# A change to a kernel

A Trainium2 kernel in Tile for eight cores. Each change is traced through the code before it is run; then its result is given, and at the end why.

## The inputs

From the reference program:

~~~python
kernel_name = 'mk_flamingo_gated_d1_seqx_r8_662c69'
~~~

The reference program's inputs, by name, type and shape, before any split over the cores:

~~~text
x: bfloat16 [16, 128, 256]
ctx_2048: bfloat16 [16, 128, 256]
g_xattn: bfloat16 [1]
g_ffn: bfloat16 [1]
L0_xattn_Wq: bfloat16 [256, 256]
L0_xattn_bq: bfloat16 [256]
L0_xattn_Wkv: bfloat16 [256, 512]
L0_xattn_bkv: bfloat16 [512]
L0_xattn_Wp: bfloat16 [256, 256]
L0_xattn_bp: bfloat16 [256]
L0_ffn_router_w: bfloat16 [32, 256]
L0_ffn_expert_bias: bfloat16 [32]
L0_ffn_gate_w: bfloat16 [32, 128, 256]
L0_ffn_up_w: bfloat16 [32, 128, 256]
L0_ffn_down_w: bfloat16 [32, 256, 128]
L0_ffn_shared_gate_w: bfloat16 [128, 256]
L0_ffn_shared_up_w: bfloat16 [128, 256]
L0_ffn_shared_down_w: bfloat16 [256, 128]
~~~

## The kernel

This version passes the check below.

~~~python
import math
import concourse.bass as bass
from concourse import mybir
from concourse.masks import make_identity
F32 = mybir.dt.float32
F16 = mybir.dt.float16
BF = mybir.dt.bfloat16
AF = mybir.ActivationFunctionType
ALU = mybir.AluOpType
AX = mybir.AxisListType
ALLC = ("core_a", "core_b", "hbm")
MAGIC = 12582912.0
LN255 = math.log(255.0)
LN255_HI = 5.5390625
GROUPS = [list(range(8))]
def input_shard_spec():
    return {
        "x": (ALLC, None, None),
        "ctx_2048": (ALLC, None, None),
        "L0_ffn_gate_w": (ALLC, None, None),
        "L0_ffn_up_w": (ALLC, None, None),
        "L0_ffn_down_w": (ALLC, None, None),
    }
def kernel(tc, ins, outs):
    nc = tc.nc
    V, S, G, T = nc.vector, nc.scalar, nc.gpsimd, nc.tensor
    out = outs[0]
    ins = {k: v[:] for k, v in ins.items()}
    with tc.sbuf_pool(name="cst", bufs=1) as cst, tc.sbuf_pool(name="wk", bufs=1) as wk:
        ms = tc.manual_schedule()
        ms.__enter__()
        pk_cm = tc.sbuf_pool(name="pk", bufs=1)
        pk = pk_cm.__enter__()
        ctx_sb = pk.tile([128, 2, 256], BF, name="ctx_sb")
        x_sb = cst.tile([128, 2, 256], BF, name="x_sb")
        wq = pk.tile([128, 2, 256], BF, name="wq")
        wkv = pk.tile([128, 2, 512], BF, name="wkv")
        wp = cst.tile([128, 4, 256], BF, name="wp")
        brow = cst.tile([1, 1024], BF, name="brow")
        gg = cst.tile([128, 2], BF, name="gg")
        rw = cst.tile([32, 256], BF, name="rw")
        eb = cst.tile([1, 32], BF, name="eb")
        wge = pk.tile([128, 5, 256], BF, name="wge")
        wue = pk.tile([128, 5, 256], BF, name="wue")
        wde = pk.tile([128, 5, 2, 128], BF, name="wde")
        nc.sync.dma_start(out=ctx_sb[:], in_=ins["ctx_2048"].rearrange("t p c -> p t c"))
        nc.scalar.dma_start(out=wkv[:], in_=ins["L0_xattn_Wkv"].rearrange("(k p) n -> p k n", p=128))
        nc.sync.dma_start(out=brow[0:1, 0:512], in_=ins["L0_xattn_bkv"][None, :])
        nc.scalar.dma_start(out=x_sb[:], in_=ins["x"].rearrange("t p c -> p t c"))
        nc.sync.dma_start(out=wq[:], in_=ins["L0_xattn_Wq"].rearrange("(k p) n -> p k n", p=128))
        nc.scalar.dma_start(out=wge[:, 0:4, :], in_=ins["L0_ffn_gate_w"].rearrange("e i d -> i e d"))
        nc.sync.dma_start(out=brow[0:1, 512:768], in_=ins["L0_xattn_bq"][None, :])
        nc.scalar.dma_start(out=wue[:, 0:4, :], in_=ins["L0_ffn_up_w"].rearrange("e i d -> i e d"))
        for e in range(4):
            nc.sync.dma_start(out=wde[:, e, :, :], in_=ins["L0_ffn_down_w"][e].rearrange("(b p) i -> p b i", p=128))
        nc.sync.dma_start(out=wge[:, 4, :], in_=ins["L0_ffn_shared_gate_w"])
        nc.sync.dma_start(out=wue[:, 4, :], in_=ins["L0_ffn_shared_up_w"])
        nc.sync.dma_start(out=wde[:, 4, :, :], in_=ins["L0_ffn_shared_down_w"].rearrange("(b p) i -> p b i", p=128))
        nc.sync.dma_start(out=rw[:], in_=ins["L0_ffn_router_w"])
        nc.sync.dma_start(out=eb[:], in_=ins["L0_ffn_expert_bias"][None, :])
        nc.sync.dma_start(out=gg[:, 0:1], in_=ins["g_xattn"][None, :].to_broadcast([128, 1]))
        nc.sync.dma_start(out=gg[:, 1:2], in_=ins["g_ffn"][None, :].to_broadcast([128, 1]))
        nc.sync.dma_start(out=brow[0:1, 768:1024], in_=ins["L0_xattn_bp"][None, :])
        idb = cst.tile([128, 128], BF, name="idb")
        idh = cst.tile([128, 128], F16, name="idh")
        make_identity(nc, idb[:])
        ones_b = cst.tile([128, 128], BF, name="ones_b")
        V.memset(ones_b[:], 1.0)
        ones_r = cst.tile([1, 256], BF, name="ones_r")
        V.memset(ones_r[:], 1.0)
        ones_f = cst.tile([128, 32], F32, name="ones_f")
        V.memset(ones_f[:], 1.0)
        neg1024 = cst.tile([128, 1], F16, name="neg1024")
        V.memset(neg1024[:], -1024.0)
        eps5 = cst.tile([128, 1], F32, name="eps5")
        V.memset(eps5[:], 1e-5)
        kstA = pk.tile([128, 2, 16, 32], F16, name="kstA")
        kstB = pk.tile([128, 2, 16, 32], F16, name="kstB")
        qst1 = pk.tile([128, 2, 16, 32], F16, name="qst1")
        qstA = pk.tile([128, 2, 16, 32], F16, name="qstA")
        qstB = cst.tile([128, 2, 16, 32], F16, name="qstB")
        wvp = pk.tile([128, 2, 16, 32], BF, name="wvp")
        bvp = pk.tile([1, 16, 32], BF, name="bvp")
        V.memset(kstB[:], 0.0)
        V.memset(kstB[:, :, :, 16:20], 1.0)
        G.memset(bvp[:], 0.0)
        G.memset(wvp[:], 0.0)
        V.memset(wp[:], 0.0)
        for j in range(4):
            nc.sync.dma_start(
                out=wp[32 * j : 32 * j + 16, :, :],
                in_=ins["L0_xattn_Wp"].rearrange("(g j d) n -> j d g n", g=4, j=4)[j],
            )
        ctxT = pk.tile([128, 2, 256], BF, name="ctxT")
        xT = pk.tile([128, 2, 256], BF, name="xT")
        vT = pk.tile([128, 4, 256], F32, name="vT")
        vd = pk.tile([128, 4, 256], F16, name="vd")
        vmine = cst.tile([128, 512], F16, name="vmine")
        vall = cst.tile([128, 8 * 512 + 16], F16, name="vall")
        vm1 = cst.tile([128, 4], F32, name="vm1")
        vm8 = cst.tile([128, 8, 4], F32, name="vm8")
        kmine = [cst.tile([128, 512], F16, name=f"kmine{g}") for g in range(4)]
        k0 = [cst.tile([128, 8, 256], F16, name=f"k0_{i}") for i in range(2)]
        kall = [None] + [cst.tile([128, 8, 512], F16, name=f"kall{g}") for g in range(1, 4)]
        def kpart(g, part):
            return k0[part][:] if g == 0 else kall[g][:, :, part * 256 : part * 256 + 256]
        qT1 = cst.tile([128, 4, 256], F16, name="qT1")
        qTA = cst.tile([128, 4, 256], F16, name="qTA")
        wmine = cst.tile([128, 4 * 768], BF, name="wmine")
        wsh = cst.tile([128, 768], BF, name="wsh")
        wall = cst.tile([128, 8, 4 * 768], BF, name="wall")
        rwT = cst.tile([128, 2, 32], BF, name="rwT")
        wsum = pk.tile([128, 512], F32, name="wsum")
        atH = cst.tile([128, 4, 256], F16, name="atH")
        atL = cst.tile([128, 4, 256], F16, name="atL")
        lsv = cst.tile([128, 4], F32, name="lsv")
        scq = cst.tile([128, 32], F32, name="scq")
        V.memset(vall[:, 4096:4112], 0.0)
        stats = wk.tile([128, 2, 6], F32, name="stats")
        mv = wk.tile([128, 2, 2], F32, name="mv")
        lnv = wk.tile([128, 2], F32, name="lnv")
        rstd = wk.tile([128, 2], F32, name="rstd")
        nmean = wk.tile([128, 2], F32, name="nmean")
        nmr = wk.tile([128, 2], F32, name="nmr")
        cvl = wk.tile([128, 4], F32, name="cvl")
        cv8 = wk.tile([128, 8, 4], F32, name="cv8")
        nmagic = wk.tile([128, 1], F32, name="nmagic")
        tg = cst.tile([128, 2], F32, name="tg")
        vmx = wk.tile([128, 4], F32, name="vmx")
        vrs = wk.tile([128, 4], F32, name="vrs")
        magic = wk.tile([128, 1], F32, name="magic")
        y_sb = [cst.tile([128, 256], BF, name=f"y_sb{t}") for t in range(2)]
        y_all = [cst.tile([128, 8, 256], BF, name=f"y_all{t}") for t in range(2)]
        x2 = [cst.tile([128, 256], F32, name=f"x2_{t}") for t in range(2)]
        hT = [cst.tile([128, 2, 128], F16, name=f"hT{t}") for t in range(2)]
        ebb = cst.tile([128, 32], F32, name="ebb")
        mhalf = cst.tile([128, 1], F32, name="mhalf")
        pbc = [cst.tile([128, 32, 128], F16, name=f"pbc{t}") for t in range(2)]
        pdr = [tc.dram_tile([32, 128], F16, name=f"pdr{t}") for t in range(2)]
        coll = tc.collective(
            replica_groups=GROUPS,
            shared_outs=[vm8[:], cv8[:], vall[:, 0:4096], wall[:]] + [k_[:] for k_ in k0 + kall[1:]] + [y_[:] for y_ in y_all],
            sems=11,
        )
        cc = coll.__enter__()
        def th(t):
            return t.rearrange("p t h d -> p (t h) d")
        def bc16(sc):
            return sc.unsqueeze(2).to_broadcast([128, 32, 16])
        pa_cm = tc.psum_pool(name="pa", bufs=1)
        pa = pa_cm.__enter__()
        def bank(shape, dtype):
            return pa.tile(shape, dtype, name="st", bufs=4)
        def s1_bank(shape, dtype):
            return pa.tile(shape, dtype, name="s1", bufs=3)
        G.tensor_copy(wvp[:, :, :, 0:16], wkv[:, :, 256:512].rearrange("p k (h d) -> p k h d", d=16))
        G.tensor_copy(bvp[0:1, :, 0:16], brow[0:1, 256:512].rearrange("p (h d) -> p h d", d=16))
        S.preload_act_table_set("natural_log_exp_and_others")
        pt = bank([128, 2, 256], BF)
        for k in range(2):
            for t in range(2):
                T.transpose(pt[:, k, t * 128 : t * 128 + 128], ctx_sb[:, t, k * 128 : k * 128 + 128], idb[:])
        V.tensor_copy(ctxT[:], pt[:])
        psk = bank([128, 2, 256], F32)
        for t in range(2):
            for k in range(2):
                T.matmul(psk[:, t, :], ctxT[:, k, t * 128 : t * 128 + 128], wkv[:, k, 0:256], start=(k == 0), stop=False)
            T.matmul(psk[:, t, :], ones_r[0:1, 0:128], brow[0:1, 0:256], start=False, stop=True)
        V.tensor_copy(idh[:], idb[:])
        for t in range(2):
            V.bn_stats(stats[:, t, :], x_sb[:, t, :])
            V.bn_aggr(mv[:, t, :], stats[:, t, :])
        V.tensor_scalar(nmean[:], mv[:, :, 0], -1.0, None, op0=ALU.mult)
        S.activation(lnv[:], mv[:, :, 1], AF.Ln, bias=eps5[:], scale=1.0)
        S.activation(rstd[:], lnv[:], AF.Exp, scale=-0.5)
        ptx = bank([128, 2, 256], BF)
        for k in range(2):
            for t in range(2):
                T.transpose(ptx[:, k, t * 128 : t * 128 + 128], x_sb[:, t, k * 128 : k * 128 + 128], idb[:])
        S.copy(xT[:], ptx[:])
        psw = bank([128, 512], F32)
        for k in range(2):
            T.matmul(psw[:, 0:256], ones_b[:], wq[:, k, :], start=(k == 0), stop=(k == 1))
        T.matmul(psw[:, 256:512], ones_r[0:1, 0:128], brow[0:1, 512:768], start=True, stop=True)
        S.copy(wsum[:], psw[:])
        qc = pk.tile([128, 2, 256], F32, name="qc")
        G.tensor_tensor(nmr[:], nmean[:], rstd[:], op=ALU.mult)
        for t in range(2):
            G.tensor_scalar(qc[:, t, :], wsum[:, 0:256], nmr[:, t : t + 1], 0.0, op0=ALU.mult, op1=ALU.add)
            G.tensor_tensor(qc[:, t, :], qc[:, t, :], wsum[:, 256:512], op=ALU.add)
        psq = bank([128, 2, 256], F32)
        for t in range(2):
            for k in range(2):
                T.matmul(psq[:, t, :], xT[:, k, t * 128 : t * 128 + 128], wq[:, k, :], start=(k == 0), stop=(k == 1))
        psv = [bank([128, 2, 256], F32) for _ in range(2)]
        for g in range(4):
            wv = [wvp[:, k, 4 * g : 4 * g + 4, :].rearrange("p h d -> p (h d)") for k in range(2)]
            for k in range(2):
                T.matmul(psv[g // 2][:, g % 2, :], wv[k], ctxT[:, k, :], start=(k == 0), stop=False)
            T.matmul(
                psv[g // 2][:, g % 2, :],
                bvp[0:1, 4 * g : 4 * g + 4, :].rearrange("p h d -> p (h d)"),
                ones_r[0:1, :],
                start=False,
                stop=True,
            )
        def w_prep(e, mk):
            pw = mk([128, 768], BF)
            for b in range(2):
                T.transpose(pw[:, b * 128 : b * 128 + 128], wge[:, e, b * 128 : b * 128 + 128], idb[:])
                T.transpose(pw[:, 256 + b * 128 : 384 + b * 128], wue[:, e, b * 128 : b * 128 + 128], idb[:])
                T.transpose(pw[:, 512 + b * 128 : 640 + b * 128], wde[:, e, b, :], idb[:])
            dst = wmine[:, e * 768 : e * 768 + 768] if e < 4 else wsh[:]
            S.copy(dst, pw[:])
        def quant_rows(src, tag):
            am = pk.tile([128, 32], F32, name="am" + tag)
            sc = pk.tile([128, 32], F32, name="sc" + tag)
            rs = pk.tile([128, 32], F32, name="rs" + tag)
            t1 = pk.tile([128, 32, 16], F32, name="t1" + tag)
            s3 = src.rearrange("p t (h d) -> p (t h) d", d=16)
            V.tensor_reduce(am[:], s3, op=ALU.max, axis=AX.X, apply_absolute_value=True)
            V.tensor_scalar(sc[:], am[:], 1.0 / 127.0, 1e-8, op0=ALU.mult, op1=ALU.max)
            V.reciprocal(rs[:], sc[:])
            V.tensor_tensor(t1[:], s3, bc16(rs[:]), op=ALU.mult)
            V.tensor_scalar(t1[:], t1[:], MAGIC, MAGIC, op0=ALU.add, op1=ALU.subtract)
            return t1, sc
        t1k, sck = quant_rows(psk[:], "k")
        kd = pk.tile([128, 32, 16], F32, name="kd")
        V.tensor_tensor(kd[:], t1k[:], bc16(sck[:]), op=ALU.mult)
        S.copy(th(kstA[:])[:, :, 0:16], kd[:])
        G.tensor_copy(th(kstB[:])[:, :, 0:16], kd[:])
        qf = pk.tile([128, 2, 256], F32, name="qf")
        def q_bias(t):
            V.scalar_tensor_tensor(qf[:, t, :], psq[:, t, :], rstd[:, t : t + 1], qc[:, t, :], op0=ALU.mult, op1=ALU.add)
        q_bias(0)
        V.tensor_tensor(th(kstA[:])[:, :, 16:32], kd[:], th(kstA[:])[:, :, 0:16], op=ALU.subtract)
        q_bias(1)
        G.memset(qstB[:], 0.0)
        G.memset(qstB[:, :, :, 18], LN255_HI)
        G.memset(qstB[:, :, :, 19], LN255 - LN255_HI)
        G.memset(magic[:], MAGIC)
        G.memset(nmagic[:], -MAGIC)
        def k_piece(g):
            ptk = s1_bank([128, 512], F16) if g == 0 else bank([128, 512], F16)
            for i, st in enumerate((kstA, kstB)):
                for t in range(2):
                    T.transpose(
                        ptk[:, i * 256 + t * 128 : i * 256 + t * 128 + 128],
                        st[:, t, 4 * g : 4 * g + 4, :].rearrange("p h d -> p (h d)"),
                        idh[:],
                    )
            if g == 0:
                for i in range(2):
                    S.copy(kmine[0][:, 256 * i : 256 * i + 256], ptk[:, 256 * i : 256 * i + 256])
                    cc.remote_dma_broadcast_einops(
                        k0[i][:], kmine[0][:, 256 * i : 256 * i + 256], remote_sem=cc.sems[(1, 10)[i]], repeat="R p f -> S p R f"
                    )
                return
            S.copy(kmine[g][:], ptk[:])
            cc.remote_dma_broadcast_einops(kall[g][:], kmine[g][:], remote_sem=cc.sems[1 + g], repeat="R p f -> S p R f")
        k_piece(0)
        w_prep(0, s1_bank)
        t1q, sq_ = quant_rows(qf[:], "q")
        S.copy(th(qst1[:])[:, :, 0:16], t1q[:])
        V.tensor_copy(th(qst1[:])[:, :, 16:32], t1q[:])
        V.tensor_scalar(scq[:], sq_[:], 0.25, None, op0=ALU.mult)
        for j in range(2):
            V.tensor_reduce(vm1[:, 2 * j : 2 * j + 2], psv[j][:], op=ALU.max, axis=AX.X, apply_absolute_value=True)
        cc.remote_dma_broadcast_einops(vm8[:], vm1[:], remote_sem=cc.sems[0], repeat="R p f -> S p R f")
        qd = pk.tile([128, 32, 16], F32, name="qd")
        G.tensor_tensor(qd[:], t1q[:], bc16(scq[:]), op=ALU.mult)
        def q_transposes(st, dst):
            for g0, g1 in ((0, 1), (1, 4)):
                ptq = (s1_bank if g0 == 0 and st is qst1 else bank)([128, (g1 - g0) * 256], F16)
                for g in range(g0, g1):
                    for t in range(2):
                        T.transpose(
                            ptq[:, (g - g0) * 256 + t * 128 : (g - g0) * 256 + t * 128 + 128],
                            st[:, t, 4 * g : 4 * g + 4, :].rearrange("p h d -> p (h d)"),
                            idh[:],
                        )
                S.copy(dst[:, g0:g1, :].rearrange("p g t -> p (g t)"), ptq[:])
        q_transposes(qst1, qT1)
        k_piece(1)
        for j in range(2):
            S.copy(vT[:, 2 * j : 2 * j + 2, :], psv[j][:])
        def q_rest1():
            for h_ in range(2):
                S.copy(th(qstA[:])[:, :, 16 * h_ : 16 * h_ + 16], qd[:])
            G.tensor_tensor(th(qstB[:])[:, :, 0:16], qd[:], th(qstA[:])[:, :, 0:16], op=ALU.subtract)
        def q_rest2():
            q_transposes(qstA, qTA)
        def v_scale():
            cc.wait_inc(cc.sems[0], 16, acquire=[vm8[:]])
            V.tensor_reduce(vmx[:], vm8[:].rearrange("p r c -> p c r"), op=ALU.max, axis=AX.X)
            V.tensor_scalar(vmx[:], vmx[:], 1.0 / 127.0, 1e-8, op0=ALU.mult, op1=ALU.max)
            V.reciprocal(vrs[:], vmx[:])
            for g in range(4):
                G.tensor_scalar(vT[:, g, :], vT[:, g, :], vrs[:, g : g + 1], MAGIC, op0=ALU.mult, op1=ALU.add)
        def v_acc():
            for g in range(4):
                S.activation(vd[:, g, :], vT[:, g, :], AF.Identity, bias=nmagic[:], accum_out=cvl[:, g : g + 1])
            S.activation(lsv[:], vmx[:], AF.Ln)
        def v_send():
            ptv = bank([128, 2, 4, 4, 32], F16)
            for t in range(2):
                for g in range(4):
                    T.transpose(ptv[:, t, g].rearrange("p h d -> p (h d)"), vd[:, g, t * 128 : t * 128 + 128], idh[:])
            S.copy(
                vmine[:].rearrange("p (a d) -> p a d", d=16), ptv[:].rearrange("p t g h d -> p (t g h) d")[:, :, 0:16]
            )
            cc.remote_dma_broadcast_einops(
                vall[:, 0:4096].rearrange("p (r f) -> p r f", r=8), vmine[:], remote_sem=cc.sems[5], repeat="R p f -> S p R f"
            )
            cc.remote_dma_broadcast_einops(cv8[:], cvl[:], remote_sem=cc.sems[9], repeat="R p f -> S p R f")
        def w_send():
            cc.remote_dma_broadcast_einops(wall[:], wmine[:], remote_sem=cc.sems[6], repeat="R p f -> S p R f")
            prw = bank([128, 2, 32], BF)
            for k in range(2):
                T.transpose(prw[:, k, :], rw[:, k * 128 : k * 128 + 128], idb[0:32, 0:32])
            S.copy(rwT[:], prw[:])
        def gates1():
            G.tensor_scalar(tg[:], gg[:], -2.0, 80.0, op0=ALU.mult, op1=ALU.min)
        def gates2():
            S.activation(tg[:], tg[:], AF.Exp)
        def gates3():
            G.tensor_scalar(tg[:], tg[:], 1.0, 1.0, op0=ALU.mult, op1=ALU.add)
        def gates4():
            V.reciprocal(tg[:], tg[:])
            G.tensor_scalar(tg[:], tg[:], 2.0, -1.0, op0=ALU.mult, op1=ALU.add)
        cv = wk.tile([128, 4], F32, name="cv")
        qms, reds, accs, ers = {}, {}, {}, {}
        blocks = [(t, g) for t in range(2) for g in range(4)]
        units = [(t, g, qu, hl) for t, g in blocks for qu in range(4) for hl in range(4)]
        def s1_mm(u):
            t, g, qu, hl = units[u]
            rows = slice(32 * hl, 32 * hl + 32)
            ps = s1_bank([128, 512], F32)
            T.matmul(
                ps[:],
                qT1[rows, g, t * 128 : t * 128 + 128],
                kpart(g, 0)[rows, 2 * qu : 2 * qu + 2, :],
                start=True,
                stop=True,
                tile_position=(32 * hl, 0),
            )
            return ps
        def s1_red(u, ps):
            t, g, qu, hl = units[u]
            if u % 16 == 0:
                reds[t, g] = wk.tile([128, 4, 4], F32, name="red", bufs=2)
            V.tensor_reduce(reds[t, g][:, hl, qu : qu + 1], ps[:], op=ALU.max, axis=AX.X)
            if u % 16 == 15:
                nm = wk.tile([128, 4], F32, name="nm", bufs=2)
                V.tensor_reduce(nm[:], reds[t, g][:], op=ALU.max, axis=AX.X, negate=True)
                hs = slice(4 * g, 4 * g + 4)
                G.tensor_tensor(nm[:], nm[:], scq[:, t * 16 + 4 * g : t * 16 + 4 * g + 4], op=ALU.mult)
                G.tensor_copy(qstB[:, t, hs, 16], nm[:])
                G.tensor_tensor(qstB[:, t, hs, 17], nm[:], qstB[:, t, hs, 16], op=ALU.subtract)
                pend.append((t, g))
        pend = []
        def qm_flush():
            while pend:
                t, g = pend.pop(0)
                qms[t, g] = wk.tile([128, 128], F16, name="qm", bufs=3)
                ptm = bank([128, 128], F16)
                T.transpose(ptm[:], qstB[:, t, 4 * g : 4 * g + 4, :].rearrange("p h d -> p (h d)"), idh[:])
                S.copy(qms[t, g][:], ptm[:])
        def cv_fin():
            cc.wait_inc(cc.sems[9], 16, acquire=[cv8[:]])
            V.tensor_reduce(cv[:], cv8[:].rearrange("p r c -> p c r"), op=ALU.add, axis=AX.X)
            V.tensor_scalar(cv[:], cv[:], -1024.0, None, op0=ALU.mult)
        later, act_q = [], []
        acc = pa.tile([128, 256], F32, name="acc")
        def pv(t, g, q4, part):
            e, r = ers[t, g, q4]
            for kk in (2 * part, 2 * part + 1):
                kt = q4 * 4 + kk
                for hl in range(4):
                    v0 = kt * 256 + 16 * (4 * g + hl)
                    T.matmul(
                        acc[32 * hl : 32 * hl + 32, 0:128],
                        vall[:, v0 : v0 + 32],
                        r[:, hl, kk * 128 : kk * 128 + 128],
                        start=(kt == 0),
                        stop=(kt == 15),
                        tile_position=(0, 32 * hl),
                        skip_group_check=True,
                    )
            for kk in ((0,), (1, 2, 3))[part]:
                kt = q4 * 4 + kk
                for hl in range(4):
                    T.matmul(
                        acc[32 * hl : 32 * hl + 32, 128:256],
                        ones_f[:],
                        e[:, hl, kk * 128 : kk * 128 + 128],
                        start=False,
                        stop=(kt == 15),
                        tile_position=(0, 32 * hl),
                        skip_group_check=True,
                    )
            if q4 == 3 and part == 1:
                ls = ab.tile([128, 128], F32, name="ls", bufs=2)
                rc = ab.tile([128, 128], F32, name="rc", bufs=2)
                ov = ab.tile([128, 128], F32, name="ov", bufs=2)
                tq = slice(t * 128, t * 128 + 128)
                if (t, g) == (1, 3):
                    S.activation(ls[:], acc[:, 128:256], AF.Ln)
                    S.activation(rc[:], ls[:], AF.Exp, scale=-1.0, bias=lsv[:, g : g + 1])
                    V.scalar_tensor_tensor(ov[:], acc[:, 0:128], cv[:, g : g + 1], rc[:], op0=ALU.add, op1=ALU.mult)
                    V.tensor_copy(atH[:, g, tq], ov[:])
                    V.tensor_tensor(atL[:, g, tq], ov[:], atH[:, g, tq], op=ALU.subtract)
                    return
                asb = ab.tile([128, 256], F32, name="asb", bufs=2)
                S.copy(asb[:], acc[:])
                act_q.append(lambda: S.activation(ls[:], asb[:, 128:256], AF.Ln))
                act_q.append(lambda: S.activation(ov[:], asb[:, 0:128], AF.Identity, bias=cv[:, g : g + 1]))
                def last():
                    S.activation(rc[:], ls[:], AF.Exp, scale=-1.0, bias=lsv[:, g : g + 1])
                    later.append(lambda E: E.tensor_tensor(ov[:], ov[:], rc[:], op=ALU.mult))
                    later.append(lambda E: E.tensor_copy(atH[:, g, tq], ov[:]))
                    later.append(lambda E: E.tensor_tensor(atL[:, g, tq], ov[:], atH[:, g, tq], op=ALU.subtract))
                act_q.append(last)
        def mid_hops(t, mbank):
            P = {}
            if t == 0:
                G.memset(mhalf[:], -0.5)
            tq = slice(t * 128, t * 128 + 128)
            def wtile(shape, dtype, name):
                P[name] = wk.tile(shape, dtype, name=name + str(t))
                return P[name]
            def h0():
                pso = mbank([128, 256], F32)
                P["pso"] = pso
                for g in range(4):
                    T.matmul(pso[:], atH[:, g, tq], wp[:, g, :], start=(g == 0), stop=False)
                    T.matmul(pso[:], atL[:, g, tq], wp[:, g, :], start=False, stop=False)
                T.matmul(pso[:], ones_r[0:1, 0:128], brow[0:1, 768:1024], start=False, stop=True)
                if t == 0:
                    pbe = mbank([128, 32], F32)
                    T.matmul(pbe[:], ones_r[0:1, 0:128], eb[:], start=True, stop=True)
                    V.tensor_copy(ebb[:], pbe[:])
            def h1():
                st2 = wtile([128, 6], F32, "st2")
                mv2 = wtile([128, 2], F32, "mv2")
                rs2 = wtile([128, 1], F32, "rs2")
                hf = wtile([128, 256], F32, "hf")
                hh = wtile([128, 256], F16, "hh")
                hl_ = wtile([128, 256], F16, "hl_")
                V.bn_stats(st2[:], x2[t][:])
                V.bn_aggr(mv2[:], st2[:])
                S.activation(rs2[:], mv2[:, 1:2], AF.Ln, bias=eps5[:])
                S.activation(rs2[:], rs2[:], AF.Exp, scale=-0.5)
            def h1b():
                rs2, mv2, hf, hh, hl_ = (P[n_] for n_ in ("rs2", "mv2", "hf", "hh", "hl_"))
                V.tensor_scalar(hf[:], x2[t][:], mv2[:, 0:1], rs2[:], op0=ALU.subtract, op1=ALU.mult)
                E = V if t == 0 else G
                E.tensor_copy(hh[:], hf[:])
                E.tensor_tensor(hl_[:], hf[:], hh[:], op=ALU.subtract)
            def h2():
                ph = mbank([128, 2, 2, 128], F16)
                hTl = wtile([128, 2, 128], F16, "hTl")
                for j, src in enumerate((P["hh"], P["hl_"])):
                    for k in range(2):
                        T.transpose(ph[:, j, k, :], src[:, k * 128 : k * 128 + 128], idh[:])
                S.copy(hT[t][:], ph[:, 0])
                S.copy(hTl[:], ph[:, 1])
            def h3():
                psl = mbank([128, 32], F32)
                P["psl"] = psl
                for j, src in enumerate((hT[t], P["hTl"])):
                    for k in range(2):
                        T.matmul(psl[:], src[:, k, :], rwT[:, k, :], start=(j == 0 and k == 0), stop=(j == 1 and k == 1))
                if t == 0:
                    P["psl"] = wtile([128, 32], F32, "lg")
                    V.tensor_copy(P["psl"][:], psl[:])
            def h4():
                ab_ = wtile([128, 32], F32, "ab_")
                ey = wtile([128, 32], F32, "ey")
                S.activation(ab_[:], P["psl"][:], AF.Abs)
                S.activation(ey[:], ab_[:], AF.Exp, scale=-1.0)
            def h5():
                w1 = wtile([128, 32], F32, "w1")
                w2 = wtile([128, 32], F32, "w2")
                sp = wtile([128, 32], F32, "sp")
                V.tensor_scalar(w1[:], P["ey"][:], 1.0, None, op0=ALU.add)
                V.scalar_tensor_tensor(w2[:], w1[:], 1.0, P["ey"][:], op0=ALU.subtract, op1=ALU.subtract)
                V.scalar_tensor_tensor(w2[:], P["psl"][:], 0.0, w2[:], op0=ALU.max, op1=ALU.subtract)
                S.activation(sp[:], w1[:], AF.Ln)
            def h6():
                sp, w2 = P["sp"], P["w2"]
                sco = wtile([128, 32], F32, "sco")
                V.tensor_tensor(sp[:], sp[:], w2[:], op=ALU.add)
                V.tensor_scalar(sp[:], sp[:], 1e-37, None, op0=ALU.max)
                S.activation(sp[:], sp[:], AF.Ln)
                S.activation(sco[:], sp[:], AF.Exp, scale=0.5)
                if t == 1:
                    S.preload_act_table_set("silu_and_others")
            def h6b():
                sco = P["sco"]
                sel_s = wtile([128, 32], F32, "sel_s")
                top = wtile([128, 8], F32, "top")
                pr = wtile([128, 32], F32, "pr")
                ssum = wtile([128, 1], F32, "ssum")
                srec = wtile([128, 1], F32, "srec")
                prh = wtile([128, 32], F16, "prh")
                V.tensor_tensor(sel_s[:], sco[:], ebb[:], op=ALU.add)
                V.max(top[:], sel_s[:])
                V.scalar_tensor_tensor(pr[:], sel_s[:], top[:, 3:4], sco[:], op0=ALU.is_ge, op1=ALU.mult, accum_out=ssum[:])
                V.tensor_scalar(ssum[:], ssum[:], 1e-20, None, op0=ALU.add)
                V.reciprocal(srec[:], ssum[:])
                V.tensor_scalar(prh[:], pr[:], srec[:], None, op0=ALU.mult)
            def h7():
                ppt = mbank([32, 128], F16)
                pT = wtile([32, 128], F16, "pT")
                T.transpose(ppt[:], P["prh"][:], idh[:])
                V.tensor_copy(pT[:], ppt[:])
                nc.sync.dma_start(out=pdr[t][:, :], in_=pT[:])
                nc.sync.dma_start(
                    out=pbc[t][:].rearrange("p e k -> p (e k)"),
                    in_=pdr[t][:, :].rearrange("e k -> (e k)")[None, :].to_broadcast([128, 32 * 128]),
                )
            def h0x():
                V.scalar_tensor_tensor(x2[t][:], P["pso"][:], tg[:, 0:1], x_sb[:, t, :], op0=ALU.mult, op1=ALU.add)
            return [h0, h0x, h1, h1b, h2, h3, h4, h5, h6, h6b, h7]
        cc.wait_inc(cc.sems[1], 16, acquire=[k0[0][:]])
        LEAD = 20
        extra = {
            0: q_rest1, 1: lambda: k_piece(2), 2: gates1, 3: v_scale, 4: lambda: w_prep(1, bank), 6: q_rest2,
            8: v_acc, 9: lambda: w_prep(2, bank), 10: lambda: k_piece(3), 11: lambda: w_prep(3, bank), 13: v_send,
            14: gates2, 15: gates3, 16: lambda: w_prep(4, bank), 17: gates4, 18: w_send,
        }
        nxt = [s1_mm(0), s1_mm(1)]
        for u in range(LEAD):
            if u == 14:
                cc.wait_inc(cc.sems[2], 16, acquire=[kall[1][:]])
            if u + 2 < LEAD:
                nxt.append(s1_mm(u + 2))
            s1_red(u, nxt.pop(0))
            if u in extra:
                extra[u]()
            if u == 18:
                cc.wait_inc(cc.sems[10], 16, acquire=[k0[1][:]])
        cc.wait_inc(cc.sems[5], 16, acquire=[vall[:, 0:4096]])
        pk_cm.__exit__(None, None, None)
        egroups = [list(range(i, i + 4)) for i in range(0, 32, 4)] + [[32]]
        items = [(t, eg) for t in range(2) for eg in egroups]
        NI = len(items)
        cs = {}
        def wsl(e):
            return wsh[:] if e == 32 else wall[:, e // 4, (e % 4) * 768 : (e % 4) * 768 + 768]
        def ffn_mm(k, views):
            t, eg = items[k]
            for j, e in enumerate(eg):
                w = wsl(e)
                for part in range(2):
                    for kk in range(2):
                        T.matmul(
                            views[j][:, part * 128 : part * 128 + 128],
                            w[:, part * 256 + kk * 128 : part * 256 + kk * 128 + 128],
                            hT[t][:, kk, :],
                            start=(kk == 0),
                            stop=(kk == 1),
                        )
        eus = {}
        def early_mm(k, mk):
            eus[k] = [mk([128, 2, 256], F32) for _ in range(2)]
            ffn_mm(k, [eus[k][j // 2][:, j % 2, :] for j in range(4)])
            c = wk.tile([128, 4, 256], F16, name=f"ce{k}")
            cs[k] = (c[:, :, 0:128], c[:, :, 128:256], False, c)
        def early_clip(k, q_):
            V.tensor_scalar(cs[k][3][:, 2 * q_ : 2 * q_ + 2], eus[k][q_][:], 7.0, -7.0, op0=ALU.min, op1=ALU.max)
        with tc.sbuf_pool(name="ab", bufs=1) as ab:
            steps = [(t, g, q4) for t, g in blocks for q4 in range(4)]
            LAG = 2
            uu = LEAD
            qm_flush()
            hops0 = mid_hops(0, bank)
            mid_at = {27: (0, 1, 2), 28: (3,), 29: (4,), 30: (5, 6, 7), 31: (8, 9)}
            for i in range(32 + LAG):
                s1p = []
                def one_unit():
                    u = uu + len(s1p)
                    if u < len(units):
                        s1p.append((u, s1_mm(u)))
                if i in (2, 6):
                    cc.wait_inc(cc.sems[4 if i == 6 else 3], 16, acquire=[kall[3 if i == 6 else 2][:]])
                if i < 32:
                    t, g, q4 = steps[i]
                    e = ab.tile([128, 4, 512], F32, name="e", bufs=3)
                    r = ab.tile([128, 4, 512], F16, name="r", bufs=4)
                    ers[t, g, q4] = (e, r)
                    pst = {hl: bank([128, 512], F32) for hl in (2, 3, 0, 1)}
                    def st_mm(hl, kk, part):
                        rows = slice(32 * hl, 32 * hl + 32)
                        kt = q4 * 4 + kk
                        c0 = (kt % 2) * 128
                        rhs = qTA[rows, g, t * 128 : t * 128 + 128] if part == 0 else qms[t, g][rows, :]
                        T.matmul(
                            pst[hl][:, kk * 128 : kk * 128 + 128],
                            kpart(g, part)[rows, kt // 2, c0 : c0 + 128],
                            rhs,
                            start=(part == 0 and kk == 0),
                            stop=(part == 1),
                            tile_position=(32 * hl, 0),
                            skip_group_check=True,
                        )
                    a_, b_ = (2, 3), (0, 1)
                    one_unit()
                    for kk in range(4):
                        for hl in a_:
                            st_mm(hl, kk, 0)
                        if kk == 0:
                            one_unit()
                    for kk in range(4):
                        for hl in a_:
                            st_mm(hl, kk, 1)
                        for hl in b_:
                            st_mm(hl, kk, 0)
                    for hl in a_:
                        S.activation(e[:, hl, :], pst[hl][:], AF.Exp)
                    if i >= LAG:
                        pv(*steps[i - LAG], 0)
                    one_unit()
                    for kk in range(4):
                        for hl in b_:
                            st_mm(hl, kk, 1)
                    one_unit()
                    for hl in b_:
                        S.activation(e[:, hl, :], pst[hl][:], AF.Exp)
                    if act_q and i % 4 != 3:
                        act_q.pop(0)()
                    E = V if i >= 28 else G
                    G.tensor_scalar(r[:, 2:4], e[:, 2:4], 1.0, 1024.0, op0=ALU.mult, op1=ALU.add)
                    if later:
                        later.pop(0)(E)
                    G.tensor_scalar(r[:, 0:2], e[:, 0:2], 1.0, 1024.0, op0=ALU.mult, op1=ALU.add)
                    if later:
                        later.pop(0)(E)
                for u, ps in s1p:
                    s1_red(u, ps)
                uu += len(s1p)
                if i == 2:
                    cv_fin()
                if i == 32:
                    cc.wait_inc(cc.sems[6], 16, acquire=[wall[:]])
                if i >= LAG:
                    if i >= 32:
                        pv(*steps[i - LAG], 0)
                    pv(*steps[i - LAG], 1)
                if i % 4 == 3:
                    qm_flush()
                    if act_q and i < 32:
                        act_q.pop(0)()
                if i in mid_at:
                    for h_ in mid_at[i]:
                        hops0[h_]()
                if i == 31:
                    while act_q:
                        act_q.pop(0)()
                    while later:
                        later.pop(0)(V)
            H = mid_hops(1, lambda *a: psrc[0](*a))
            psrc = [s1_bank]
            early_mm(0, bank)
            hops0[10]()
            H[0]()
            early_clip(0, 0)
            early_clip(0, 1)
            early_mm(1, bank)
            H[1]()
            H[2]()
            early_clip(1, 0)
            H[3]()
            early_clip(1, 1)
            early_mm(2, s1_bank)
            H[4]()
            early_clip(2, 0)
            early_clip(2, 1)
            assert not act_q and not later
        pa_cm.__exit__(None, None, None)
        with tc.psum_pool(name="pf", bufs=1) as pf, tc.sbuf_pool(name="fb", bufs=1) as fb:
            def mbank(shape, dtype):
                return pf.tile(shape, dtype, name="m", bufs=2)
            seven = fb.tile([128, 2], F32, name="seven")
            V.memset(seven[:, 0:1], 7.0)
            V.memset(seven[:, 1:2], 14.0)
            gus = {}
            def up(k):
                gus[k] = pf.tile([128, 4, 256], F32, name="gu", bufs=3)
                ffn_mm(k, [gus[k][:, j, :] for j in range(4)])
            def clip(k):
                n = len(items[k][1])
                c = fb.tile([128, 4, 256], F16, name="c", bufs=8)
                V.tensor_scalar(c[:, 0:n], gus[k][:, 0:n], 7.0, -7.0, op0=ALU.min, op1=ALU.max)
                cs[k] = (c[:, :, 0:128], c[:, :, 128:256], False)
            def clip_u(k):
                n = len(items[k][1])
                cu = fb.tile([128, 4, 128], F16, name="cu", bufs=4)
                V.tensor_scalar(cu[:, 0:n], gus[k][:, 0:n, 128:256], 7.0, -7.0, op0=ALU.min, op1=ALU.max)
                cs[k] = cu
            def clip_g(k):
                n = len(items[k][1])
                cg = fb.tile([128, 4, 128], F32, name="cg", bufs=4)
                S.activation(cg[:, 0:n], gus[k][:, 0:n, 0:128], AF.Relu, bias=seven[:, 0:1])
                S.activation(cg[:, 0:n], cg[:, 0:n], AF.Relu, scale=-1.0, bias=seven[:, 1:2])
                cs[k] = (cg, cs[k], True)
            a1s, as_, ss, ys = {}, {}, {}, {}
            def silu(k):
                n = len(items[k][1])
                cg, cu, flip = cs[k][0:3]
                ss[k] = fb.tile([128, 4, 128], F16, name="s", bufs=4)
                if flip:
                    S.activation(ss[k][:, 0:n], cg[:, 0:n], AF.Silu, scale=-1.0, bias=seven[:, 0:1])
                else:
                    S.activation(ss[k][:, 0:n], cg[:, 0:n], AF.Silu)
            def prod(k, eng):
                n = len(items[k][1])
                a1s[k] = fb.tile([128, 4, 128], F16, name="a1", bufs=6)
                eng.tensor_tensor(a1s[k][:, 0:n], ss.pop(k)[:, 0:n], cs.pop(k)[1][:, 0:n], op=ALU.mult)
            def mul(k):
                t, eg = items[k]
                if eg[0] == 32:
                    as_[k] = a1s.pop(k)
                    return
                as_[k] = fb.tile([128, 4, 128], F16, name="a", bufs=3)
                V.tensor_tensor(as_[k][:], a1s.pop(k)[:], pbc[t][:, eg[0] : eg[0] + 4, :], op=ALU.mult)
            def down(k):
                t, eg = items[k]
                for j, e in enumerate(eg):
                    if t not in ys:
                        ys[t] = mbank([128, 256], F32)
                    T.matmul(ys[t][:], as_[k][:, j, :], wsl(e)[:, 512:768], start=(e == 0), stop=(e == 32))
                del as_[k]
                if eg[0] == 32:
                    V.scalar_tensor_tensor(y_sb[t][:], ys[t][:], tg[:, 1:2], x2[t][:], op0=ALU.mult, op1=ALU.add)
                    cc.remote_dma_broadcast_einops(
                        y_all[t][:], y_sb[t][:], remote_sem=cc.sems[7 + t], repeat="R p f -> S p R f"
                    )
                    cc.wait_inc(cc.sems[7 + t], 16, acquire=[y_all[t][:]])
                    nc.sync.dma_start(
                        out=out.rearrange("(r t) p c -> p r t c", t=2)[:, :, t, :],
                        in_=y_all[t][:],
                    )
            psrc[0] = mbank
            up(3)
            H[5]()
            H[6]()
            clip_u(3)
            H[7]()
            clip_g(3)
            up(4)
            clip_u(4)
            H[8]()
            clip_g(4)
            up(5)
            clip(5)
            H[9]()
            up(6)
            clip_u(6)
            clip_g(6)
            up(7)
            clip(7)
            on_act = {10, 12, 14}
            up_at = [0, 0, 1, 2, 4, 5, 7, 8, 10, 11]
            on_dve = {2, 5, 8, 11, 13, 15, 17}
            for j in range(NI + 5):
                if j < NI:
                    silu(j)
                if 0 <= j - 3 < NI:
                    mul(j - 3)
                if j < NI and j not in on_dve:
                    prod(j, G)
                if 0 <= j - 1 < NI and j - 1 in on_dve:
                    prod(j - 1, V)
                for k in [8 + i_ for i_, a_ in enumerate(up_at) if a_ == j]:
                    up(k)
                    if k in on_act:
                        clip_u(k)
                        clip_g(k)
                    else:
                        clip(k)
                    if k == 8:
                        H[10]()
                if 0 <= j - 4 < NI:
                    down(j - 4)
        coll.__exit__(None, None, None)
        ms.__exit__(None, None, None)
~~~

## The check

Each version is built for the chip and then run in the instruction-level simulator with its race detector on. The run must end, and the outputs must be finite and agree with the reference within bounds. A version can fail by a data race, a semaphore race, a deadlock, NaN or inf, wrong values, a read of memory that it has not written, or a refusal by the build. The simulator fills memory that was never written with NaN and refuses most reads of bytes that still belong to an earlier tile. Tile gives a tile its slot at its first write; tiles of one tag take their slots in the order in which the code first writes them, while other ready work may be reordered; a deadlock over slots is found when the kernel is built.

## Change 1, to the kernel above

~~~diff
--- before.py
+++ after.py
@@ -454,9 +454,8 @@
             def h1b():
                 rs2, mv2, hf, hh, hl_ = (P[n_] for n_ in ("rs2", "mv2", "hf", "hh", "hl_"))
                 V.tensor_scalar(hf[:], x2[t][:], mv2[:, 0:1], rs2[:], op0=ALU.subtract, op1=ALU.mult)
-                E = V if t == 0 else G
-                E.tensor_copy(hh[:], hf[:])
-                E.tensor_tensor(hl_[:], hf[:], hh[:], op=ALU.subtract)
+                V.tensor_copy(hh[:], hf[:])
+                V.tensor_tensor(hl_[:], hf[:], hh[:], op=ALU.subtract)
             def h2():
                 ph = mbank([128, 2, 2, 128], F16)
                 hTl = wtile([128, 2, 128], F16, "hTl")
@@ -568,6 +567,13 @@
             ffn_mm(k, [eus[k][j // 2][:, j % 2, :] for j in range(4)])
             c = wk.tile([128, 4, 256], F16, name=f"ce{k}")
             cs[k] = (c[:, :, 0:128], c[:, :, 128:256], False, c)
+        def early_copy(k):
+            c = cs[k][3]
+            for q_ in range(2):
+                S.copy(c[:, 2 * q_ : 2 * q_ + 2], eus[k][q_][:])
+        def early_trim(k):
+            c = cs[k][3]
+            V.tensor_scalar(c[:], c[:], 7.0, -7.0, op0=ALU.min, op1=ALU.max)
         def early_clip(k, q_):
             V.tensor_scalar(cs[k][3][:, 2 * q_ : 2 * q_ + 2], eus[k][q_][:], 7.0, -7.0, op0=ALU.min, op1=ALU.max)
         with tc.sbuf_pool(name="ab", bufs=1) as ab:
@@ -634,7 +640,7 @@
                     G.tensor_scalar(r[:, 2:4], e[:, 2:4], 1.0, 1024.0, op0=ALU.mult, op1=ALU.add)
                     if later:
                         later.pop(0)(E)
-                    G.tensor_scalar(r[:, 0:2], e[:, 0:2], 1.0, 1024.0, op0=ALU.mult, op1=ALU.add)
+                    (V if i == 31 else G).tensor_scalar(r[:, 0:2], e[:, 0:2], 1.0, 1024.0, op0=ALU.mult, op1=ALU.add)
                     if later:
                         later.pop(0)(E)
                 for u, ps in s1p:
@@ -670,21 +676,18 @@
             early_mm(1, bank)
             H[1]()
             H[2]()
-            early_clip(1, 0)
+            early_copy(1)
             H[3]()
-            early_clip(1, 1)
+            early_trim(1)
             early_mm(2, s1_bank)
+            early_copy(2)
             H[4]()
-            early_clip(2, 0)
-            early_clip(2, 1)
+            early_trim(2)
             assert not act_q and not later
         pa_cm.__exit__(None, None, None)
         with tc.psum_pool(name="pf", bufs=1) as pf, tc.sbuf_pool(name="fb", bufs=1) as fb:
             def mbank(shape, dtype):
                 return pf.tile(shape, dtype, name="m", bufs=2)
-            seven = fb.tile([128, 2], F32, name="seven")
-            V.memset(seven[:, 0:1], 7.0)
-            V.memset(seven[:, 1:2], 14.0)
             gus = {}
             def up(k):
                 gus[k] = pf.tile([128, 4, 256], F32, name="gu", bufs=3)
@@ -694,26 +697,18 @@
                 c = fb.tile([128, 4, 256], F16, name="c", bufs=8)
                 V.tensor_scalar(c[:, 0:n], gus[k][:, 0:n], 7.0, -7.0, op0=ALU.min, op1=ALU.max)
                 cs[k] = (c[:, :, 0:128], c[:, :, 128:256], False)
-            def clip_u(k):
+            def clip_a(k):
                 n = len(items[k][1])
-                cu = fb.tile([128, 4, 128], F16, name="cu", bufs=4)
-                V.tensor_scalar(cu[:, 0:n], gus[k][:, 0:n, 128:256], 7.0, -7.0, op0=ALU.min, op1=ALU.max)
-                cs[k] = cu
-            def clip_g(k):
-                n = len(items[k][1])
-                cg = fb.tile([128, 4, 128], F32, name="cg", bufs=4)
-                S.activation(cg[:, 0:n], gus[k][:, 0:n, 0:128], AF.Relu, bias=seven[:, 0:1])
-                S.activation(cg[:, 0:n], cg[:, 0:n], AF.Relu, scale=-1.0, bias=seven[:, 1:2])
-                cs[k] = (cg, cs[k], True)
+                c = fb.tile([128, 4, 256], F16, name="c", bufs=8)
+                S.copy(c[:, 0:n], gus[k][:, 0:n])
+                V.tensor_scalar(c[:, 0:n], c[:, 0:n], 7.0, -7.0, op0=ALU.min, op1=ALU.max)
+                cs[k] = (c[:, :, 0:128], c[:, :, 128:256], False)
             a1s, as_, ss, ys = {}, {}, {}, {}
             def silu(k):
                 n = len(items[k][1])
                 cg, cu, flip = cs[k][0:3]
                 ss[k] = fb.tile([128, 4, 128], F16, name="s", bufs=4)
-                if flip:
-                    S.activation(ss[k][:, 0:n], cg[:, 0:n], AF.Silu, scale=-1.0, bias=seven[:, 0:1])
-                else:
-                    S.activation(ss[k][:, 0:n], cg[:, 0:n], AF.Silu)
+                S.activation(ss[k][:, 0:n], cg[:, 0:n], AF.Silu)
             def prod(k, eng):
                 n = len(items[k][1])
                 a1s[k] = fb.tile([128, 4, 128], F16, name="a1", bufs=6)
@@ -746,22 +741,19 @@
             up(3)
             H[5]()
             H[6]()
-            clip_u(3)
+            clip(3)
             H[7]()
-            clip_g(3)
             up(4)
-            clip_u(4)
+            clip_a(4)
             H[8]()
-            clip_g(4)
             up(5)
             clip(5)
             H[9]()
             up(6)
-            clip_u(6)
-            clip_g(6)
+            clip_a(6)
             up(7)
             clip(7)
-            on_act = {10, 12, 14}
+            on_act = {9, 10, 11, 12, 13, 14, 15}
             up_at = [0, 0, 1, 2, 4, 5, 7, 8, 10, 11]
             on_dve = {2, 5, 8, 11, 13, 15, 17}
             for j in range(NI + 5):
@@ -776,8 +768,7 @@
                 for k in [8 + i_ for i_, a_ in enumerate(up_at) if a_ == j]:
                     up(k)
                     if k in on_act:
-                        clip_u(k)
-                        clip_g(k)
+                        clip_a(k)
                     else:
                         clip(k)
                     if k == 8:
~~~

### Trace

1. Hunks in order.
- `h1b`: the copy to `hh` and the subtraction into `hl_` move to V for t = 1; t = 0 is unchanged.
- New `early_copy` (S, PSUM `eus[k]` to F16 `ce{k}`) and `early_trim` (V, in place on `ce{k}`).
- `r[:, 0:2]` for i = 31 moves from G to V.
- Items 1 and 2 use `early_copy`/`early_trim` instead of `early_clip`.
- `seven`, `clip_u`, `clip_g` and tags `cu` and `cg` go. `clip_a` arrives: a tile of tag `c` (bufs=8), written first by S, trimmed by V.
- `silu` loses its flip branch.
- The order before the loop becomes clip(3), clip_a(4), clip(5), clip_a(6), clip(7).
- `on_act` grows to {9..15}, and the loop calls `clip_a`.

2. `h1b` for t = 1. V writes `hf`, then `hh`, then `hl_`. `hf` and `hh` are SBUF tiles of 128 partitions, legal on V. The reader is `h2`, whose transposes wait for the tracked writes. The subtraction follows the copy on one engine, a read after write for which the Trainium skill requires a semaphore; Tile tracks that dependency. Nothing is left open here.

3. `early_copy(1)`. `eus[1][q_]` is a [128, 2, 256] F32 bank, and the destination `c[:, 2*q_ : 2*q_ + 2]` is [128, 2, 256] F16 in SBUF. S may read PSUM. Loops q_ = 0 and 1 cover rows 0..3 of `c`, so `early_trim` reads only written bytes. `silu(1)` and `prod(1)` read `cs[1]` later. Item 0 keeps two `early_clip` calls. Item 2 takes two `s1` banks while `ph` takes the third: `pso` was released by `H[1]`, which precedes. S does `early_copy(2)` before the copies in `h2`; those copies need transposes of `hh` from V, and V has no earlier operation waiting on `h2`. No cycle appears.

4. Could rounding to F16 before the clip alter values? Clipping at 7.0, exactly representable, is monotone, so round-then-clip equals clip-then-round. A finite value beyond the F16 range would be a question, but gate and up projections of a normalised row give no sign of one. Precision moves only for the items formerly in `cg`, which was F32: their gate is now F16, as items 5 and 7 already had. Not a visible value fault.

5. `r[:, 0:2]` on V at i = 31: e and r are SBUF tiles, the operation is a plain tensor_scalar, and the reader is `pv` on T. V waits for the b_ exponentials on S. S waits for T's `st_mm`. T's banks were freed by earlier exponentials and, for one of them, by V's earlier copy of `psl`. At i = 31 the units are exhausted (20 + 4·27 = 128), so no `s1_red` is held behind it. Closed.

6. Removed names. `seven`, `clip_u` and `clip_g` have no remaining caller; `cs[k][0:3]` still unpacks three values from `clip_a`. The third is unused. `prod` reads `cs.pop(k)[1]`, which is `c[:, :, 128:256]`. Space shrinks: 4·1024 bytes of `cu` and 4·2048 bytes of `cg` go, while `c` stays at 8 slots.

7. Does tag `c` still have enough slots? Before the change the items in `c` were 5, 7, 8, 9, 11, 13, 15, 16, 17: nine tiles, and only the ninth, at j = 11, needed a returned slot. Now every item from 3 to 17 uses it: fifteen tiles.

8. First writes in code order. Before the loop: 3, 4, 5, 6, 7, five slots. At j = 0, `up_at` has two zeros, so 8 and 9: seven slots. At j = 1, item 10: eight slots, full. At j = 2, `up_at[3] = 2`, so `up(11)` and `clip_a(11)` ask for a ninth.

9. Who gives one back by then? A `c` tile is read last by `silu(k)` and `prod(k)`. By j = 2 the loop has issued silu(0), silu(1), silu(2), whose inputs are the `ce` tiles, not tag `c`. The first `c` tile to be read for the last time is item 3's, by `silu(3)` at j = 3, with `prod(3, G)` in the same trip (3 is not in `on_dve`). So no slot of the eight is free at j = 2, whatever the allocator's choice among them.

10. Is that a mere stall or a cycle? 11 is in the new `on_act`, so its first write is `S.copy(c[:, 0:n], gus[k][:, 0:n])` on S. `silu(3)` is also on S, one trip later. The kernel runs under `ms = tc.manual_schedule()`. With S in code order, the copy for item 11 waits for a slot, the slot waits for `silu(3)`, and `silu(3)` stands behind the copy. The Trainium skill gives ScalarE a strict FIFO queue, so nothing at run time moves `silu(3)` ahead.

11. Could the build place `silu(3)` first? The body of `manual_schedule` is not printed. If ready work on S were reordered, `silu(3)` would have its inputs, `s` has its fourth slot for item 3, `a1` has six slots, and the wait would dissolve. The name and the hand-placed calls point to code order on each engine. Relevant too: in the printed attention loop four `one_unit` calls precede the `s1_red` calls with three `s1` slots; that wait crosses from T to V, so it is satisfiable with each queue in order and proves no reordering inside one queue.

12. Would the earlier arrangement have met the same thing? Item 11 was written by V with `c` slots to spare, and `cu`/`cg` for item 12 came at j = 4, after item 3's silu and product at j = 3. So every former reuse came after its release in code order; the new one does not.

13. Remaining trips, for completeness. Item 12 at j = 4 would need the second release; only 3 and 4 have been read by then, 4 in that same trip by `silu(4)` and `prod(4, G)` before the clip, so it would suffice if item 11 had passed. `gu` with three slots: by up(11), gu(8) has been read by `clip(8)` at j = 0, so a slot is available.

14. Weighing. Data ordering, shapes, operand legality and values close. The one fault is the ninth `c` tile at j = 2, written first on S ahead of the S instruction that frees a slot. It is met while building, before any simulated value. The forecast is a deadlock over slots, with the doubt resting on whether the unseen scheduler keeps code order on S.

Verdict before the run: it deadlocks (chance of passing: 22 in 100).

### Result

The version deadlocked.

~~~text
concourse.bass_interp.DeadlockException: Deadlock detected!
Tile c_3856 (needed by I-3857, InstTensorCopy from kernel.py::703) is waiting for a slot of tag 'c' (without tag= or offset=, a tile's tag is its name) of pool 'fb' (bufs=8); all of that tag's slots are held by c_3671, c_3697, c_3723, c_3754, c_3774, c_3785, c_3810, c_3834.
If the tiles on a line above must be live at the same time, raise bufs= for their tag or give some of them another tag.
Core 0, ins I-3858, InstTensorScalarPtr from kernel.py::704 deadlocked waiting for instruction I-3857, InstTensorCopy from kernel.py::703 to complete in instruction I-3858
Core 0, ins I-3860, InstActivation from kernel.py::711 deadlocked waiting for instruction I-3857, InstTensorCopy from kernel.py::703 to start in instruction I-3860
Core 0, ins I-3862, InstTensorTensor from kernel.py::722 deadlocked waiting for instruction I-3858, InstTensorScalarPtr from kernel.py::704 to start in instruction I-3862
Core 0, ins I-3864, InstTensorTensor from kernel.py::715 deadlocked waiting for instruction I-3860, InstActivation from kernel.py::711 to complete in instruction I-3864
Core 0, ins I-3866, InstTensorTensor from kernel.py::715 deadlocked waiting for instruction I-3862, InstTensorTensor from kernel.py::722 to start in instruction I-3866
Core 0, ins I-3866, InstTensorTensor from kernel.py::715 deadlocked waiting for instruction I-3864, InstTensorTensor from kernel.py::715 to start in instruction I-3866
Core 0, ins I-3868, InstActivation from kernel.py::711 deadlocked waiting for instruction I-3860, InstActivation from kernel.py::711 to start in instruction I-3868
Core 0, ins I-3870, InstTensorTensor from kernel.py::722 deadlocked waiting for instruction I-3862, InstTensorTensor from kernel.py::722 to start in instruction I-3870
Core 0, ins I-3870, InstTensorTensor from kernel.py::722 deadlocked waiting for instruction I-3866, InstTensorTensor from kernel.py::715 to start in instruction I-3870
[cut]
~~~

## Trying a fix

Steps 8 to 10 found this: c_3856, first written by the InstTensorCopy I-3857, is item 11's tile, and the eight holders c_3671 to c_3834 belong to items 3 to 10. The InstActivation I-3860 is `silu(3)`, queued behind it. A repair must supply a ninth slot in both `c` declarations.

~~~diff
--- before.py
+++ after.py
@@ -695,10 +695,10 @@
             def clip(k):
                 n = len(items[k][1])
-                c = fb.tile([128, 4, 256], F16, name="c", bufs=8)
+                c = fb.tile([128, 4, 256], F16, name="c", bufs=9)
                 V.tensor_scalar(c[:, 0:n], gus[k][:, 0:n], 7.0, -7.0, op0=ALU.min, op1=ALU.max)
                 cs[k] = (c[:, :, 0:128], c[:, :, 128:256], False)
             def clip_a(k):
                 n = len(items[k][1])
-                c = fb.tile([128, 4, 256], F16, name="c", bufs=8)
+                c = fb.tile([128, 4, 256], F16, name="c", bufs=9)
                 S.copy(c[:, 0:n], gus[k][:, 0:n])
                 V.tensor_scalar(c[:, 0:n], c[:, 0:n], 7.0, -7.0, op0=ALU.min, op1=ALU.max)
~~~

Nine slots hold items 3 to 11. Items 12 and 13, at j = 4 and 5, take those of 3 and 4; item 14, at j = 7, finds 5 released by `prod(5, V)` at j = 6, and the later reuses also follow their releases. The slot adds 2048 bytes per partition against 12288 removed with `cu` and `cg`. The remaining risk is a value or ordering fault that the deadlock hid, which seems small. Chance of passing: 90 in 100.

The patched version passed the check.

The run confirms that nine slots end the deadlock and that the outputs stay within bounds; it says nothing of a chip, where the patched version was not run. The patch cures the fault and adds no order, giving up 2048 bytes per partition. "A repair must supply a ninth slot" is too strong: by the count, eight slots are also enough if item 11 is written after `prod(3, G)` and item 13 after `prod(5, V)`. Moving item 11 alone is not enough while it stays ahead of item 13. Item 13 at j = 5 would then need the slot of item 5, which `prod(5, V)` reads only at j = 6, and on V that product stands behind the trim of item 13. Neither arrangement was run.

## Why change 1 failed

The deciding rule is that S keeps code order here, so a slot wait on S cannot be met by a later instruction of S. It comes from the message, since the body of `manual_schedule` is not printed. In the passing kernel item 11 was only the fifth `c` tile, and each reuse came after the reads that freed it. The build stops while the instructions are being ordered, so nothing reaches a chip.

The trace in hindsight. The forecast was right, and by the real cause; steps 8 to 10 decided it, and their numbers hold when recounted. Step 13 set out to cover the remaining trips but stopped at item 12; item 13 would have met a second cycle with eight slots. Step 11 rested on the unprinted body of `manual_schedule`; the message settles that doubt, since I-3860 waits for I-3857 to start. Step 4 guessed that gate and up values stay in F16 range. The pass of the patched version, whose `clip_a` still copies to F16 before it trims, shows that the outputs stay within bounds in the simulator.

To carry over. When a change moves more items onto one tile tag, or makes a different engine write that tag first, count, at each first write in code order, the tiles of that tag that are written and not yet past their last access, the new one included. Where the count exceeds `bufs`, find the last accesses that free a slot. If, for every tile that holds a slot, such an access stands later on the writing engine under a manual schedule, or waits through another engine for the blocked write, the build deadlocks.
